# A change to a kernel

A Trainium2 kernel in raw Bass. Each change is traced through the code before it is run; then its result is given, and at the end why.

## The inputs

The reference program's inputs, by name, type and shape:

~~~text
x: float32 [16, 128, 256]
ctx_2048: float32 [16, 128, 256]
g_xattn: float32 [2]
g_ffn: float32 [2]
L0_xattn_Wq: float32 [256, 256]
L0_xattn_bq: float32 [256]
L0_xattn_Wkv: float32 [256, 512]
L0_xattn_bkv: float32 [512]
L0_xattn_Wp: float32 [256, 256]
L0_xattn_bp: float32 [256]
L0_ffn_w_norm: float32 [256]
L0_ffn_w_router: float32 [256, 32]
L0_ffn_w_gate: float32 [32, 256, 176]
L0_ffn_w_up: float32 [32, 256, 176]
L0_ffn_w_down: float32 [32, 176, 256]
L0_ffn_sw_gate: float32 [256, 704]
L0_ffn_sw_up: float32 [256, 704]
L0_ffn_sw_down: float32 [704, 256]
L0_ffn_w_shared_gate: float32 [256, 1]
L1_xattn_time_decay: float32 [256]
L1_xattn_time_first: float32 [256]
L1_ffn_gate_w: float32 [256, 8]
L1_ffn_w_gate: float32 [8, 256, 176]
L1_ffn_w_up: float32 [8, 256, 176]
L1_ffn_w_down: float32 [8, 176, 256]
L1_ffn_sw_gate: float32 [256, 352]
L1_ffn_sw_up: float32 [256, 352]
L1_ffn_sw_down: float32 [352, 256]
~~~

## The kernel

This version passes the check below. Parts that the changes do not touch are left out, as marked.

~~~python
from contextlib import ExitStack
import numpy as np
import concourse.bass as bass
from concourse import mybir
ALU = mybir.AluOpType
ACT = mybir.ActivationFunctionType
AX = mybir.AxisListType
F32 = mybir.dt.float32
BF16 = mybir.dt.bfloat16
F16 = mybir.dt.float16
U8 = mybir.dt.uint8
U16 = mybir.dt.uint16
U32 = mybir.dt.uint32
ds = bass.ds
P = 128
# ... lines 16 to 19 left out
def program(nc, a, out, stop=None):
    x, ctx_in = a["x"], a["ctx_2048"]
    B, T, C = x.shape
    NT = B
    NTOK = NT * T
    H = 16
    HD = C // H
    CK = C // P
# ... lines 28 to 35 left out
    G = 4
    NG = NT // G
    assert T == P and F0 == F1 and CK == 2 and NTOK == 2048
    ROW = C + 3 * K0
# ... lines 40 to 47 left out
    with ExitStack() as whole:
# ... lines 49 to 53 left out
        bank = whole.enter_context(nc.psum_tensor("bank", [P, 8, 512], F32))
        def flat(b0, b1):
            return bank[:, b0:b1, :].rearrange("p b n -> p (b n)")
        x_sb = sb("x_sb", [P, NT, C])
        ctxT = sb("ctxT", [P, CK, NTOK])
        ident = sb("ident", [P, P])
# ... lines 60 to 63 left out
        tgates = sb("tgates", [P, 4])
        stats = sb("stats", [P, NT, 6])
        mv = sb("mv", [P, NT, 2])
# ... lines 67 to 80 left out
        s_wf, s_wn, s_wr = sem("ffn0_weights_loaded"), sem("ffn0_norm_loaded"), sem("ffn0_router_loaded")
# ... lines 82 to 86 left out
        late_sems = ("turned_outputs", "outputs_copied", "projections", "projections_added", "group_statistics", "deviations",
                     "rows_normalised", "turned_rows", "rows_copied", "router_products", "logits_copied", "exponents_ready",
# ... lines 89 to 91 left out
        sm_ = {n: sem("f0_" + n) for n in late_sems}
        mix_sems = ("pool_steps", "fades_spread", "starts_ready", "numbers_ready", "destinations_ready", "rows_copied", "keys_normalised",
                    "keys_turned", "mixed_ready", "mixed_turned", "rows_normalised", "rows_turned", "exponentials", "mixed_added",
# ... lines 95 to 107 left out
        rows0 = qspace[:, 0:NT * ROW].rearrange("p (t c) -> p t c", c=ROW)
# ... lines 109 to 111 left out
        before, every = sb("before", [P, P], BF16), sb("every", [P, P], BF16)
# ... lines 113 to 116 left out
        dev, rec, nm = sb("dev", [P, 2, NT]), sb("rec", [P, 2, NT]), sb("nm", [P, 2, NT])
        xa, xb = sb("xa", [P, NT]), sb("xb", [P, NT])
        def tiles(g):
            return range(g * G, (g + 1) * G)
        with ExitStack() as attention:
# ... lines 122 to 129 left out
            NHEAD = NT * H
            NBLK = NHEAD * NBLOCK
            NUNIT = 2 * NHEAD
            query2 = sa("query2", [P, 2, H, P], BF16)
            top = sa("top", [P, NBLK])
            shift = sa("shift", [P, NHEAD])
            bias = sa("bias", [P, NHEAD])
# ... lines 137 to 147 left out
            s_unit, s_exp = sem("score_units_ready"), sem("exponentials_finished")
# ... lines 149 to 156 left out
            def half(n):
                return slice(KB * (n % 2), KB * (n % 2) + KB)
# ... lines 159 to 161 left out
            group_of = [(0, 2), (2, 2)] + [(n, 4) for n in range(4, NHEAD, 4)]
# ... lines 163 to 166 left out
            def fill_maxima(pe, block, count):
                for b in range(block, min(block + count, NBLK)):
# ... lines 169 to 180 left out
                    if k == 2 and b >= 12:
                        pe.wait_ge(s_q2[t % 2], 32 * (t // 2 + 1))
                        q, rows = query2[:, t % 2, h, :], slice(0, P)
                    else:
                        q, rows = qT_all[half(h), h // 2, t * P:(t + 1) * P], half(h)
                    pe.matmul(bank[:, k, :], q, kT[rows, h // 2, kb * 512:(kb + 1) * 512], start=True, stop=True).then_inc(s_blk, 1)
                return min(block + count, NBLK)
            def fill_unit(pe, u):
                if u >= NUNIT:
# ... lines 190 to 194 left out
                if u >= 2:
                    pe.wait_ge(s_exp, u - 1)
# ... lines 197 to 201 left out
            def sum_values(pe, step, count, u):
                for step in range(step, step + count):
                    m, r = divmod(step, NT)
                    t, h = divmod(m, H)
                    if m >= NHEAD or u < NUNIT and m + BEHIND + (2 if h == 0 else 1) > u // 2:
                        return step
                    if r == 0:
                        if m == 0:
                            pe.wait_ge(sq_["copies_ready"], scalar_count["turned values", 3])
                        pe.wait_ge(s_wide, m + 1)
                        if h == 0 and t > 0:
                            pe.wait_ge(s_ofree, t)
                    mm = pe.matmul(bank[:, 7, h * HD:(h + 1) * HD], weight[:, m % 3, r // 2, :, r % 2], v_sb[:, r, h * HD:(h + 1) * HD],
                                   start=(r == 0), stop=(r == NT - 1))
                    if r == NT - 1:
                        mm.then_inc(s_val, 1)
                return step + 1
            def turn_outputs(pe, g, b):
                for c in range(CK):
# ... lines 221 to 233 stand in the diff
                    block = fill_maxima(pe, block, 2)
                    u = fill_unit(pe, u)
                    block = fill_maxima(pe, block, 1)
                    step = sum_values(pe, step, 9, u)
# ... lines 238 to 240 left out
                    step = sum_values(pe, step, 9, u)
                    u = fill_unit(pe, u)
                    step = sum_values(pe, step, 9, u)
                def unit_and_values():
                    nonlocal u, step
                    u = fill_unit(pe, u)
                    step = sum_values(pe, step, 9, u)
                unit_and_values()
                unit_and_values()
                pe.wait_ge(s_max, NRED)
                turn_outputs(pe, 0, 0)
                unit_and_values()
# ... lines 253 to 279 stand in the diff
                return instruction.then_inc(sm_["vector_steps"], 1)
            def settled(ve):
                ve.wait_ge(sm_["vector_steps"], vector_steps["n"])
            def add_projection(ve, g, banks, halves=(0, 1)):
                for k in [k for half in halves for k in (2 * half, 2 * half + 1)]:
                    t = g * G + k
                    if k % 2 == 0:
                        ve.wait_ge(sm_["projections"], 2 * g + k // 2 + 1)
                    m = ve.scalar_tensor_tensor(x_sb[:, t, :], bank[:, banks[k // 2], (k % 2) * C:(k % 2 + 1) * C], tgates[:, 0:1], x_sb[:, t, :],
                                                ALU.mult, ALU.add)
                    if k % 2:
                        m.then_inc(sm_["projections_added"], 1)
            def group_statistics(ve, g):
                ve.wait_ge(sm_["projections_added"], 2 * (g + 1))
                for t in tiles(g):
                    m = ve.bn_stats(stats[:, t, :], x_sb[:, t, :])
                step_of(ve, m)
                settled(ve)
# ... lines 298 to 303 stand in the diff
                ve.wait_ge(s_rnv, t + 1)
                ve.wait_ge(s_val, H * (t + 1))
                ve.tensor_tensor(attn[:, t, :].rearrange("p (h d) -> p h d", h=H),
                                 bank[:, 7, 0:C].rearrange("p (h d) -> p h d", h=H),
                                 rnorm[:, t % 2, :].unsqueeze(2).broadcast_to([P, H, HD]), ALU.mult).then_inc(s_ofree, 1)
            def take_maxima(ve, r):
# ... lines 310 to 319 left out
                if r in tile_end and tile_end[r] < NT - 1:
                    finish_tile(ve, tile_end[r])
            def attention_vector(ve):
                def copy_outputs(g):
                    ve.wait_ge(sm_["turned_outputs"], g + 1)
                    if g >= 2:
                        ve.wait_ge(sm_["projections"], 2 * (g - 1))
# ... lines 327 to 331 left out
                step_of(ve, ve.tensor_copy(rows0[:, :, EPAY[1]:EPAY[2]], token_f[:]))
                copy_outputs(0)
                copy_outputs(1)
                add_projection(ve, 0, (2, 2))
                copy_outputs(2)
# ... lines 337 to 344 stand in the diff
                    ac.wait_ge(s_bias, group_index[n] + 1)
                    if n >= BYTES:
                        ac.wait_ge(s_turn[(n - BYTES) % 3], 16 * ((n - BYTES) // 3 + 1))
                    if h == 0 and t >= 2:
                        ac.wait_ge(s_rn, t - 1)
                    for u in range(2):
                        ac.wait_ge(s_unit, 2 * n + u + 1)
                        ac.activation(weight8[:, n % BYTES, u * 1024:(u + 1) * 1024], unit[u], ACT.Exp, bias=bias[:, n:n + 1],
                                      scale=sq_all[:, n:n + 1], accum_out=norm[:, t % 2, h, u:u + 1]).then_inc(s_exp, 1)
            def pad_queries(sp, t):
                for parity in range(2):
                    rows = slice(KB * parity, KB * parity + KB)
                    sp.dma_start(query2[rows, t % 2, parity:H:2, :], qT_all[rows, :, t * P:(t + 1) * P]).then_inc(s_q2[t % 2], 16)
            def attention_sync(sp):
                stores = [(table[512 * r:512 * (r + 1), :].rearrange("(p f) c -> p f c", p=P), width)
                          for table, width in ((answered, C), (dispatched1, ROW1)) for r in range(table.shape[0] // 512)]
                for n in range(NHEAD):
                    t, h = divmod(n, H)
                    if h == 1 and t + 1 < NT:
                        if t > 0:
                            sp.wait_ge(s_max, last_reduction(NBLOCK * H * t - 1) + 1)
                            sp.wait_ge(s_exp, 2 * H * t)
# ... lines 367 to 372 left out
                    sp.wait_ge(s_exp, 2 * n + 2)
# ... lines 374 to 383 left out
            def attention_pool(po):
                make_biases(po, 1)
                make_biases(po, 2)
                for n in range(NHEAD):
# ... lines 388 to 392 left out
                    if n in (9, 13, 17, 21):
                        g = (n - 9) // 4
                        po.tensor_tensor(x_sb[:, g * G:(g + 1) * G, :], x_sb[:, g * G:(g + 1) * G, :], bp_all[:].unsqueeze(1).broadcast_to([P, G, C]), ALU.add)
# ... lines 396 to 398 left out
                    if h == H - 1:
                        if t >= 2:
                            po.wait_ge(s_ofree, t - 1)
                        po.wait_ge(s_exp, 2 * (n + 1))
                        po.tensor_tensor(rnorm[:, t % 2, :], norm[:, t % 2, :, 0], norm[:, t % 2, :, 1], ALU.add).then_inc(s_rn, 1)
            with ExitStack() as prepare:
# ... lines 405 to 428 left out
                scalar_count = counted(("context", 0), ("context", 1), ("deviations", 0), ("normalised", 0), ("deviations", 1), ("high parts", 0),
                                       ("context", 3), ("context", 2), ("middle parts", 0), ("values", 0), ("high parts", 1), ("values", 3),
                                       ("deviations", 2), ("rows", 0), ("middle parts", 1), ("normalised", 1), ("values", 2), ("deviations", 3),
# ... lines 432 to 451 left out
                def widened(scales):
                    return scales.unsqueeze(2).broadcast_to([P, G * H, HD])
                def prepare_sync(sp):
                    def fetch_x(g):
                        sp.dma_start(x_sb[:, g * G:(g + 1) * G, :], xr[:, g * G:(g + 1) * G, :]).then_inc(s_x[g], 16)
# ... lines 457 to 474 left out
                    with nc.allow_non_contiguous_dma(reason="256 biases or weights, one per partition, and one column"):
# ... lines 476 to 481 left out
                        sp.dma_start(wrt[:, :, E0:E0 + 1], a["L0_ffn_w_shared_gate"].rearrange("(c p) n -> p c n", p=P)).then_inc(s_wr, 16)
                        sp.dma_start(decay[:], a["L1_xattn_time_decay"].rearrange("(c p) -> p c", p=P)).then_inc(s_td, 16)
                        sp.dma_start(u_first[:], a["L1_xattn_time_first"].rearrange("(c p) -> p c", p=P)).then_inc(s_td, 16)
                    sp.dma_start(wrt[:, :, 0:E0], a["L0_ffn_w_router"].rearrange("(c p) n -> p c n", p=P)).then_inc(s_wr, 16)
# ... lines 486 to 503 left out
                def prepare_tensor(pe):
                    def turn_context(g, b):
                        pe.wait_ge(s_ctx[g], 16)
                        for c in range(CK):
                            for k in range(G):
                                mm = pe.transpose(bank[:, b + c, k * P:(k + 1) * P], ctx_sb[:, g * G + k, c * P:(c + 1) * P], ident[:])
                        mm.then_inc(s_prep_tensor, 1)
                    def turn_rows(g, b):
                        pe.wait_ge(s_prep_scalar, scalar_count["normalised", g])
                        for c in range(CK):
                            for k in range(G):
                                mm = pe.transpose(bank[:, b + c, k * P:(k + 1) * P], xn[:, k, c * P:(c + 1) * P], ident[:])
                        mm.then_inc(s_prep_tensor, 1)
                    def project(which, rows, w, b):
                        for pair in range(2):
                            pe.matmul(bank[:, b + pair, :], bias_ones[:], bias_parts[:, which:which + 1, :].broadcast_to([96, 2, C]),
# ... lines 520 to 538 left out
                    def turn_values(c, half, b):
                        view = bank[:, b, :].bitcast(BF16)
                        for k in range(NT // 2):
                            r = NT // 2 * half + k
# ... lines 543 to 562 left out
                    turn_rows(0, 2)
# ... lines 564 to 572 left out
                    turn_rows(1, 0)
                    project_values(1, 4)
                    read(("keys read", 3))
                    turn_rows(2, 2)
                    project_queries(1, 0)
                    copied(("values", 1))
                    turn_rows(3, 4)
# ... lines 580 to 593 left out
                def prepare_vector(ve):
                    def statistics(g):
                        ve.wait_ge(s_x[g], 16)
                        for t in tiles(g):
                            m = ve.bn_stats(stats[:, t, :], x_sb[:, t, :])
                        step(m)
                        settle()
                        for t in tiles(g):
                            m = ve.bn_aggr(mv[:, t, :], stats[:, t, :])
                        m.then_inc(s_prep_vector, 1)
                    def inverses(g0, g1):
                        s = slice(g0 * G, g1 * G)
                        ve.wait_ge(s_prep_vector, vector_count["statistics", g1 - 1])
                        ve.wait_ge(s_prep_scalar, scalar_count["deviations", g0])
                        step(ve.reciprocal(rstd[:, s], std[:, s]))
                        settle()
                        ve.scalar_tensor_tensor(nmr[:, s], mv[:, s, 0], -1.0, rstd[:, s], ALU.mult, ALU.mult).then_inc(s_prep_vector, 1)
                    def step(instruction):
                        return step_of(ve, instruction)
                    def settle():
                        settled(ve)
# ... lines 615 to 639 left out
                    def split_last():
                        buffer = split[keys_split_in[3][0]]
                        ve.wait_ge(s_prep_scalar, scalar_count["middle parts", 3])
                        for k in range(G):
                            n = slice(k * H, (k + 1) * H)
# ... lines 645 to 740 left out
                def prepare_scalar(ac):
                    def normalise(g):
                        ac.wait_ge(s_prep_vector, vector_count["inverses", g])
                        if g > 0:
                            ac.wait_ge(s_prep_tensor, tensor_count["rows", g - 1])
                        for k in range(G):
                            t = g * G + k
                            m = ac.activation(xn[:, k, :], x_sb[:, t, :], ACT.Identity, bias=nmr[:, t:t + 1], scale=rstd[:, t:t + 1])
                        m.then_inc(s_prep_scalar, 1)
# ... lines 750 to 752 left out
                    def root(g0, g1):
                        s = slice(g0 * G, g1 * G)
                        ac.wait_ge(s_prep_vector, vector_count["statistics", g1 - 1])
                        ac.activation(std[:, s], mv[:, s, 1], ACT.Sqrt, bias=eps_ln[:], scale=1.0).then_inc(s_prep_scalar, 1)
# ... lines 757 to 770 left out
                    def triple(g):
# ... lines 772 to 774 left out
                        ac.copy(split[buffer][:, :, :, 0:3 * HD].rearrange("p t h (r d) -> p (t h) r d", r=3),
                                qint[:].unsqueeze(2).broadcast_to([P, G * H, 3, HD])).then_inc(s_prep_scalar, 1)
# ... lines 777 to 783 left out
                    def copy_values(n, c, half, b):
# ... lines 785 to 787 left out
                        ac.copy(v_sb[:, NT // 2 * half:NT // 2 * (half + 1), c * P:(c + 1) * P],
# ... lines 789 to 794 left out
                    normalise(0)
# ... lines 796 to 806 left out
                    normalise(1)
# ... lines 808 to 811 left out
                    normalise(2)
# ... lines 813 to 815 left out
                    normalise(3)
# ... lines 817 to 826 left out
                    ac.activation(tgates[:], gates[:], ACT.Tanh).then_inc(s_prep_scalar, 1)
# ... lines 828 to 830 left out
                def prepare_pool(po):
                    def step(instruction):
                        steps["n"] += 1
                        return instruction.then_inc(sq_["pool_steps"], 1)
                    def settle():
                        po.wait_ge(sq_["pool_steps"], steps["n"])
                    def negate(g):
                        s = slice(g * G * H, (g + 1) * G * H)
# ... lines 839 to 846 left out
                    step(po.memset(ident[:], 0.0))
                    settle()
                    step(po.affine_select(out=ident[:], in_=ident[:], compare_op=ALU.not_equal, fill=1.0, base=0, pattern=[[-1, P]],
                                          channel_multiplier=1))
                    settle()
                    po.tensor_copy(ident_b[:], ident[:]).then_inc(sq_["constants_ready"], 1)
# ... lines 853 to 877 left out
                    step(po.tensor_scalar(bp_all[:], bp_all[:], tgates[:, 0:1], None, ALU.mult))
# ... lines 879 to 897 left out
        with ExitStack() as ffn:
# ... lines 899 to 945 left out
            def shared_answers_tensor(pe, i, g, k0=0, k1=G):
                pe.wait_ge(sm_["hidden_ready"], NW0 * (i + 1))
                if i == 0:
                    pe.wait_ge(sm_["projections_added"], 2 * NG)
# ... lines 950 to 971 left out
            def shared_answers_vector(ve, i, g, k0=0, k1=G):
                for k in range(k0, k1):
# ... lines 974 to 976 left out
                    ve.scalar_tensor_tensor(x_sb[:, t, :], bank[:, 6 + k % 2, 0:C], sgate[:, t:t + 1], x_sb[:, t, :],
# ... lines 978 to 996 left out
            def front_sync(sp):
# ... lines 998 to 1005 left out
                for g in range(NG):
                    sp.wait_ge(sm_["destinations_ready"], g + 1)
                    sp.dma_start(kept[P * (1 + g * G):P * (1 + (g + 1) * G), :].rearrange("(t p) c -> p t c", p=P),
                                 rows0[:, g * G:(g + 1) * G, :]).then_inc(s_kept, 16)
# ... lines 1010 to 1014 left out
                sp.wait_ge(sm_["projections_added"], 2 * NG)
# ... lines 1016 to 1018 left out
            def front_pool(po):
# ... lines 1020 to 1026 left out
                for g in range(NG):
                    po.wait_ge(sm_["choices_marked"], g + 1)
                    if g >= 2:
                        po.wait_ge(sm_["table_products"], g - 1)
                    for k in range(G):
                        n = slice(k * K0, (k + 1) * K0)
# ... lines 1033 to 1046 stand in the diff
                        pe.wait_ge(sm_["logits_copied"], g)
                    for k in range(G):
                        t = g * G + k
                        for c in range(CK):
                            mm = pe.matmul(bank[:, 2, k * (E0 + 1):(k + 1) * (E0 + 1)], xT[:, c, t * P:(t + 1) * P], wrt[:, c, :],
                                           start=c == 0, stop=c == CK - 1)
                    mm.then_inc(sm_["router_products"], 1)
                def places(g):
# ... lines 1055 to 1059 left out
                    for t in range(g * G + G - 1):
                        first = max(t + 1 - g * G, 0)
                        mm = pe.matmul(at[:, first * E0:], every[:], mask[:, t:t + 1, :].broadcast_to([P, G - first, E0]), start=False,
                                       stop=t == g * G + G - 2)
                    mm.then_inc(sm_["places_counted"], 1)
                def fill_table(g):
                    pe.wait_ge(sm_["slots_numbered"], 4 + 5 * (g + 1))
                    pe.wait_ge(sm_["slots_marked"], g + 1)
                    if g == 0:
                        pe.wait_ge(sm_["projections_added"], 2 * NG)
                    for n in range(G * K0):
                        mm = pe.matmul(bank[:, 7, 0:2 * E0], marked[g % 2][:, n, :], numbered[g % 2][:, n, :, :].rearrange("p a e -> p (a e)"),
                                       start=g == 0 and n == 0, stop=g == NG - 1 and n == G * K0 - 1)
                    mm.then_inc(sm_["table_products"], 1)
                def hidden0(i, c0, c1):
# ... lines 1075 to 1098 stand in the diff
                router(3)
                hidden0(0, 2, 3)
                fill_table(1)
                places(3)
                fill_table(2)
# ... lines 1104 to 1107 left out
            def front_scalar(ac):
# ... lines 1109 to 1111 left out
                def deviations(g0, g1, logs):
                    s = slice(g0 * G, g1 * G)
                    ac.wait_ge(sm_["group_statistics"], g1)
                    ac.activation(dev[:, 0, s], mv[:, s, 1], ACT.Ln, bias=eps_ln[:], scale=1.0).then_inc(sm_["scale_logs"], 1)
                    ac.activation(dev[:, 1, s], mv[:, s, 1], ACT.Ln, bias=eps_both[:], scale=1.0 + RMS_EPS).then_inc(sm_["scale_logs"], 1)
                    ac.wait_ge(sm_["scale_logs"], logs)
                    ac.activation(rec[:, :, s], dev[:, :, s], ACT.Exp, scale=-0.5).then_inc(sm_["deviations"], g1 - g0)
                def copy_rows(g):
                    ac.wait_ge(sm_["turned_rows"], g + 1)
                    for c in range(CK):
                        m = ac.activation(xT[:, c, g * 512:(g + 1) * 512], bank[:, 4 + c, :], ACT.Copy, scale=wnp[:, c:c + 1])
                    m.then_inc(sm_["rows_copied"], 1)
                def copy_logits(g):
                    ac.wait_ge(sm_["router_products"], g + 1)
                    ac.copy(lg[:, g, :, :].rearrange("p k e -> p (k e)"), bank[:, 2, 0:G * (E0 + 1)]).then_inc(sm_["logits_copied"], 1)
                def exponentials(g):
                    ac.wait_ge(sm_["exponents_ready"], g + 1)
                    ac.activation(ex[:, g, :, :], ex[:, g, :, :], ACT.Exp).then_inc(sm_["router_exponentials"], 1)
                def residuals(g):
                    ac.wait_ge(sm_["rows_normalised"], g + 1)
                    for t in tiles(g):
# ... lines 1133 to 1147 stand in the diff
                copy_rows(2)
                shared_scalar(ac, 0, 0, 1)
                ac.preload_act_table_set(LOGS)
                copy_logits(2)
# ... lines 1152 to 1155 left out
                copy_logits(3)
                exponentials(3)
                shared_scalar(ac, 0, 2, 3)
                residuals(3)
                shared_scalar(ac, 0, 3, 6)
            def front_vector(ve):
                def step(instruction):
# ... lines 1163 to 1181 stand in the diff
                    for k in range(G):
                        m = ve.max(top8[:, g * G + k, :], lg[:, g, k, 0:E0])
                    step(m)
                    step(ve.tensor_scalar(ex[:, g, :, E0 + K0], lg[:, g, :, E0], -1.0, 87.0, ALU.mult, ALU.min))
# ... lines 1186 to 1189 left out
                    ve.tensor_tensor(ex[:, g, :, 0:E0], lg[:, g, :, 0:E0], top8[:, s, 0:1].broadcast_to([P, G, E0]), ALU.subtract)
                    ve.tensor_tensor(ex[:, g, :, E0:E0 + K0], top8[:, s, 0:K0], top8[:, s, 0:1].broadcast_to([P, G, K0]),
                                     ALU.subtract).then_inc(sm_["exponents_ready"], 1)
                    settle()
                    step(ve.tensor_scalar(rows0[:, s, EPAY[0]:EPAY[1]], idx8[:, s, 0:K0], 1.0, None, ALU.add))
# ... lines 1195 to 1197 left out
                    step(ve.tensor_tensor(hot[:, g % 2, :, :].rearrange("p (t k) e -> p t k e", k=K0),
                                          number1[:].unsqueeze(1).unsqueeze(1).broadcast_to([P, G, K0, E0]),
                                          rows0[:, s, EPAY[0]:EPAY[1]].unsqueeze(3).broadcast_to([P, G, K0, E0]), ALU.is_equal))
# ... lines 1201 to 1204 left out
                def place(g):
                    s = slice(g * G, (g + 1) * G)
                    ve.wait_ge(sm_["places_counted"], g + 1)
                    at = bank[:, 3, 0:G * E0].rearrange("p (t e) -> p t e", e=E0)
                    ve.tensor_tensor(picked[:].rearrange("p (t k) e -> p t k e", k=K0), hot[:, g % 2, :, :].rearrange("p (t k) e -> p t k e", k=K0),
                                     at.unsqueeze(2).broadcast_to([P, G, K0, E0]), ALU.mult).then_inc(sm_["places_taken"], 1)
# ... lines 1211 to 1220 left out
                    step(ve.tensor_scalar(share[:, s], share[:, s], tgates[:, 2:3], None, ALU.mult))
                    step(ve.tensor_scalar(sgate[:, s], sgate[:, s], tgates[:, 2:3], None, ALU.mult))
                    settle()
                    ve.tensor_tensor(rows0[:, s, EPAY[2]:EPAY[3]], ex[:, g, :, E0:E0 + K0], share[:, s].unsqueeze(2).broadcast_to([P, G, K0]),
                                     ALU.mult).then_inc(sm_["destinations_ready"], 1)
                def mark_slots(g):
# ... lines 1227 to 1231 left out
                    ve.tensor_tensor(marked[g % 2], slot_b[:].unsqueeze(1).broadcast_to([P, G * K0, P]),
                                     at.unsqueeze(2).broadcast_to([P, G * K0, P]), ALU.is_equal).then_inc(sm_["slots_marked"], 1)
                def take_table():
                    ve.wait_ge(sm_["table_products"], NG)
                    step(ve.tensor_scalar(tile_f[:], bank[:, 7, 0:E0], float(P), None, ALU.mult))
                    settle()
                    ve.tensor_tensor(source[:], tile_f[:], bank[:, 7, E0:2 * E0], ALU.add).then_inc(sm_["rows_chosen"], 1)
                def hidden0(i, c0, c1):
# ... lines 1240 to 1256 stand in the diff
                choose(2)
                mark_slots(1)
                place(2)
                hidden0(0, 1, 2)
# ... lines 1261 to 1273 left out
            with ExitStack() as experts:
# ... lines 1275 to 1294 left out
                def experts_tensor(pe):
                    def turn_rows(e):
                        pe.wait_ge(s_er[e % RING], 16 * (e // RING + 1))
                        if e >= 2:
                            pe.wait_ge(sx_["rows_scaled"], e - 1)
                        for c in range(CK):
                            mm = pe.transpose(bank[:, e % 2, c * P:(c + 1) * P], erow[:, e % RING, c * P:(c + 1) * P], ident[:])
                        mm.then_inc(sx_["rows_turned"], 1)
# ... lines 1303 to 1311 left out
                    def turn_hidden(e):
# ... lines 1313 to 1315 left out
                        for c in range(2):
                            mm = pe.transpose(bank[0:FC, 4 + e % 2, c * P:(c + 1) * P], eh[:, e % 2, c * FC:(c + 1) * FC], ident[:])
# ... lines 1318 to 1326 left out
                    turn_rows(0)
                    for e in range(E0 + 2):
                        if e + 1 < E0:
                            turn_rows(e + 1)
# ... lines 1331 to 1364 left out
                def experts_vector(ve):
                    def read_payload(e):
                        ve.wait_ge(s_er[e % RING], 16 * (e // RING + 1))
                        pay = erow[:, e % RING, EPAY[0]:EPAY[1]].unsqueeze(1).broadcast_to([P, 2, K0])
# ... lines 1369 to 1416 left out
            with ExitStack() as mixing:
# ... lines 1418 to 1438 left out
                with ExitStack() as keys:
# ... lines 1440 to 1471 left out
                    def mixing_pool(po):
# ... lines 1473 to 1485 left out
                        po.tensor_copy(rows0[:, :, C + K1:C + 2 * K1], place_i[:]).then_inc(mx_["pool_steps"], 1)
# ... lines 1487 to 1490 left out
                        po.tensor_scalar(rows0[:, :, C + K1:C + 2 * K1], rows0[:, :, C + K1:C + 2 * K1], -FAR, None, ALU.add).then_inc(mx_["numbers_ready"], 1)
                        for g in range(NG):
                            dispatch(po, g)
                    def dispatch(po, g):
                        po.wait_ge(mx_["destinations_ready"], g + 1)
                        for t in tiles(g):
                            for k in range(K1):
                                po.indirect_dma_start(out=dispatched1, out_offset=bass.IndirectOffsetOnAxis(ap=put1[:, t, k:k + 1], axis=0),
                                                      in_=rows0[:, t, 0:ROW1], in_offset=None, bounds_check=ROWS1 - 1,
                                                      oob_is_err=False).then_inc(s_scatter1, 16)
                    def second_hidden_tensor(pe, g, c):
                        n, w = NG * NW0 + NW1 * g + c, WID1[c]
                        pe.wait_ge(mx_["rows_copied"], g + 1)
# ... lines 1504 to 1519 left out
                    def mixing_tensor(pe):
                        def turn_keys(g):
                            pe.wait_ge(mx_["keys_normalised"], g + 1)
                            for c in range(CK):
                                for k in range(G):
                                    mm = pe.transpose(bank[:, 4 + c, k * P:(k + 1) * P], rows0[:, g * G + k, c * P:(c + 1) * P], ident[:])
                            mm.then_inc(mx_["keys_turned"], 1)
                        def turn_mixed(g):
                            pe.wait_ge(mx_["mixed_ready"], g + 1)
                            for k in range(G):
                                for c in range(CK):
                                    mm = pe.transpose(bank[:, 2 + k // 2, (k % 2) * C + c * P:(k % 2) * C + (c + 1) * P], y[:, g % 2, c, k * P:(k + 1) * P], ident[:])
                            mm.then_inc(mx_["mixed_turned"], 1)
                        def turn_rows(g):
                            pe.wait_ge(mx_["rows_normalised"], g + 1)
                            for c in range(CK):
                                for k in range(G):
                                    mm = pe.transpose(bank[:, 4 + c, k * P:(k + 1) * P], rows0[:, g * G + k, c * P:(c + 1) * P], ident[:])
                            mm.then_inc(mx_["rows_turned"], 1)
# ... lines 1539 to 1545 left out
                        def router(g, answers_taken):
                            pe.wait_ge(mx_["rows_copied"], g + 1)
                            pe.wait_ge(sm_["shared_answers_added"], answers_taken)
                            if g > 0:
                                pe.wait_ge(mx_["places_copied"], 1 if g < 3 else 2)
                            else:
                                pe.wait_ge(s_v1, 16 * (3 + NW1))
                            for k in range(G):
                                t = g * G + k
                                for c in range(CK):
                                    mm = pe.matmul(bank[:, 6, k * E1:(k + 1) * E1], xT[:, c, t * P:(t + 1) * P], w1r[:, c, :], start=c == 0, stop=c == CK - 1)
                            mm.then_inc(mx_["router_products"], 1)
                        def places(g, answers_taken):
# ... lines 1559 to 1566 left out
                            pe.matmul(at, every[:], region[:].unsqueeze(1).broadcast_to([P, G, E1]), start=True, stop=False)
                            for t in range(g * G + G - 1):
                                first = max(t + 1 - g * G, 0)
                                pe.matmul(at[:, first * E1:], every[:], mask1[:, t:t + 1, :].broadcast_to([P, G - first, E1]), start=False, stop=False)
# ... lines 1571 to 1603 left out
                        turn_rows(0)
                        answers0(3, 3)
                        router(0, 15)
# ... lines 1607 to 1614 left out
                        turn_rows(1)
                        router(1, 17)
# ... lines 1617 to 1625 left out
                        turn_rows(2)
                        router(2, 19)
# ... lines 1628 to 1635 left out
                        turn_rows(3)
                        second_hidden_tensor(pe, 2, 2)
                        router(3, 23)
# ... lines 1639 to 1649 left out
                    def mixing_scalar(ac):
# ... lines 1651 to 1654 left out
                        def scales(g, name):
                            s = slice(g * G, (g + 1) * G)
                            ac.wait_ge(mx_[name + "_statistics"], g + 1)
                            ac.activation(std[:, s], mv[:, s, 1], ACT.Ln, bias=eps_ln[:], scale=1.0).then_inc(mx_["logs"], 1)
                            ac.wait_ge(mx_["logs"], count("logs"))
                            ac.activation(rstd[:, s], std[:, s], ACT.Exp, scale=-0.5).then_inc(mx_[name + "_scales"], 1)
                        def normalise(g, name, signal):
                            ac.wait_ge(mx_[name + "_offsets"], g + 1)
                            for t in tiles(g):
                                m = ac.activation(rows0[:, t, 0:C], x_sb[:, t, :], ACT.Identity, bias=nmr[:, t:t + 1], scale=rstd[:, t:t + 1])
                            m.then_inc(mx_[signal], 1)
# ... lines 1666 to 1684 left out
                        def copy_rows(g):
                            ac.wait_ge(mx_["rows_turned"], g + 1)
                            ac.copy(xT[:, :, g * 512:(g + 1) * 512], flat(4, 6).rearrange("p (c n) -> p c n", c=CK)).then_inc(mx_["rows_copied"], 1)
                        def copy_logits(g):
                            ac.wait_ge(mx_["router_products"], g + 1)
                            ac.copy(lg1[:, g * G:(g + 1) * G, :].rearrange("p k e -> p (k e)"), bank[:, 6, 0:G * E1]).then_inc(mx_["logits_copied"], 1)
# ... lines 1691 to 1695 left out
                        def router_exponentials(g):
                            s = slice(g * G, (g + 1) * G)
# ... lines 1698 to 1721 left out
                        normalise(0, "first", "keys_normalised")
                        normalise(1, "first", "keys_normalised")
# ... lines 1724 to 1734 left out
                        normalise(0, "second", "rows_normalised")
                        copy_rows(0)
                        scales(2, "first")
                        copy_logits(0)
                        silu1(0, 0)
                        normalise(2, "first", "keys_normalised")
# ... lines 1741 to 1748 left out
                        normalise(1, "second", "rows_normalised")
                        router_exponentials(0)
                        copy_rows(1)
                        copy_logits(1)
                        inverse(2)
                        normalise(3, "first", "keys_normalised")
# ... lines 1755 to 1759 left out
                        normalise(2, "second", "rows_normalised")
# ... lines 1761 to 1764 left out
                        copy_logits(2)
# ... lines 1766 to 1769 left out
                        normalise(3, "second", "rows_normalised")
# ... lines 1771 to 1776 left out
                        copy_logits(3)
# ... lines 1778 to 1782 left out
                    def mixing_vector(ve):
                        done = {"n": 0}
                        def step(instruction):
                            done["n"] += 1
                            return instruction.then_inc(mx_["vector_steps"], 1)
                        def settle():
                            ve.wait_ge(mx_["vector_steps"], done["n"])
                        def statistics(g, name):
                            for t in tiles(g):
                                m = ve.bn_stats(stats[:, t, :], x_sb[:, t, :])
                            step(m)
                            settle()
                            for t in tiles(g):
                                m = ve.bn_aggr(mv[:, t, :], stats[:, t, :])
                            m.then_inc(mx_[name + "_statistics"], 1)
                        def combine(g):
# ... lines 1799 to 1801 left out
                            for k in range(K0):
                                settle()
                                m = ve.tensor_tensor(x_sb[:, g * G:(g + 1) * G, :], x_sb[:, g * G:(g + 1) * G, :],
# ... lines 1805 to 1810 left out
                        def offsets(g, name):
                            s = slice(g * G, (g + 1) * G)
                            ve.wait_ge(mx_[name + "_scales"], g + 1)
                            ve.wait_ge(mx_[name + "_statistics"], g + 1)
                            ve.scalar_tensor_tensor(nmr[:, s], mv[:, s, 0], -1.0, rstd[:, s], ALU.mult, ALU.mult).then_inc(mx_[name + "_offsets"], 1)
# ... lines 1816 to 1849 left out
                        def add_mixed(g):
                            ve.wait_ge(mx_["mixed_turned"], g + 1)
                            for k in range(G):
                                t = g * G + k
                                m = ve.scalar_tensor_tensor(x_sb[:, t, :], bank[:, 2 + k // 2, (k % 2) * C:(k % 2 + 1) * C], tgates[:, 1:2], x_sb[:, t, :],
# ... lines 1855 to 1858 left out
                        def choose(g):
                            s = slice(g * G, (g + 1) * G)
                            ve.wait_ge(mx_["logits_copied"], g + 1)
                            for t in tiles(g):
# ... lines 1863 to 1865 left out
                            for t in tiles(g):
                                m = ve.max_index(best_i[:, t, :], best[:, t, :], lg1[:, t, :])
                            step(m)
                            ve.tensor_tensor(ex1[:, s, :], best[:, s, :], best[:, s, 0:1].broadcast_to([P, G, E1]), ALU.subtract).then_inc(mx_["exponents_ready"], 1)
                            settle()
                            step(ve.tensor_scalar(rows0[:, s, C:C + K1], best_i[:, s, 0:K1], 1.0, None, ALU.add))
# ... lines 1872 to 1874 left out
                            step(ve.tensor_tensor(hot1[:, g % 2, :, :].rearrange("p (t k) e -> p t k e", k=K1),
                                                  kind1[:].unsqueeze(1).unsqueeze(1).broadcast_to([P, G, K1, E1]),
                                                  rows0[:, s, C:C + K1].unsqueeze(3).broadcast_to([P, G, K1, E1]), ALU.is_equal))
# ... lines 1878 to 1881 left out
                        def place(g):
                            s, sk_ = slice(g * G, (g + 1) * G), slice(g * G * K1, (g + 1) * G * K1)
                            ve.wait_ge(mx_["places_copied"], g + 1)
                            ve.tensor_tensor(picked1[:].rearrange("p (t k) e -> p t k e", k=K1), hot1[:, g % 2, :, :].rearrange("p (t k) e -> p t k e", k=K1),
                                             at1[:, g % 2, :].rearrange("p (t e) -> p t e", e=E1).unsqueeze(2).broadcast_to([P, G, K1, E1]),
# ... lines 1887 to 1936 left out
                        def second_answers(g, k0, k1):
                            ve.wait_ge(mx_["rows_normalised"], g + 1)
# ... lines 1939 to 2039 left out
                with ExitStack() as experts1:
# ... lines 2041 to 2051 left out
                    def experts1_sync(sp):
# ... lines 2053 to 2069 left out
                        for g in range(NG):
                            sp.wait_ge(sx_["groups_finished"], g + 1)
                            sp.dma_start(outr[:, g * G:(g + 1) * G, :], x_sb[:, g * G:(g + 1) * G, :]).then_inc(s_out, 16)
                        sp.wait_ge(s_out, 16 * NG)
                    def experts1_tensor(pe):
                        def turn_rows(b):
                            pe.wait_ge(s_er1[b % RING], rows1_fetched(b))
                            if b >= 2:
                                pe.wait_ge(sx_["rows_scaled"], E0 + b - 1)
                            for c in range(CK):
                                mm = pe.transpose(bank[:, b % 2, c * P:(c + 1) * P], erow1[:, (E0 + b) % RING, c * P:(c + 1) * P], ident[:])
                            mm.then_inc(sx_["rows_turned"], 1)
# ... lines 2082 to 2148 left out
                    def experts1_vector(ve):
# ... lines 2150 to 2179 left out
                        for g in range(NG):
                            ve.wait_ge(s_got[g], 32 * G)
                            s = slice(g * G, (g + 1) * G)
                            ve.tensor_tensor(x_sb[:, s, :], x_sb[:, s, :], got1_group(g, 0), ALU.add).then_inc(sx_["first_choices_added"], 1)
                            ve.wait_ge(sx_["first_choices_added"], g + 1)
                            ve.tensor_tensor(x_sb[:, s, :], x_sb[:, s, :], got1_group(g, 1), ALU.add).then_inc(sx_["groups_finished"], 1)
# ... lines 2186 to 2214 left out
~~~

## The check

Each version is built for the chip and then run in the instruction-level simulator with its race detector on. The run must end, and the outputs must be finite and agree with the reference within bounds. A version can fail by a data race, a semaphore race, a deadlock, NaN or inf, wrong values, a read of memory that it has not written, or a refusal by the build. The simulator fills memory that was never written with NaN and refuses most reads of bytes that still belong to an earlier tile. The race detector takes semaphore waits and drains, with what follows from them, as order. Queue order serves between TensorE's matmuls and transposes, except in the row-tile case below; on another engine it does not order a compute instruction's write after an earlier compute instruction's read, whatever the distance. It also counts as data races, when nothing orders them, two engines on one PSUM bank and 32-partition quadrant, reads included; two matmuls from different row tiles of one tiling mode into one bank and quadrant; and two Pool instructions in which different Q7 cores both read or both write the same 16 partitions, the cores being counted from each operand's start partition. A wait on an engine's compute instruction covers its earlier compute instructions. Most reads of SBUF or PSUM bytes last written under another tensor's name are refused, padding included.

## Change 1, to the kernel above

~~~diff
--- before.py
+++ after.py
@@ -221,13 +221,22 @@
                     for k in range(G):
                         mm = pe.transpose(bank[:, b + c, k * P:(k + 1) * P], attn[:, g * G + k, c * P:(c + 1) * P], ident[:])
                 mm.then_inc(sm_["turned_outputs"], 1)
-            def project_half(pe, g, half, b):
+            def project_half(pe, g, half, b, part=(0, 1)):
                 pe.wait_ge(sm_["outputs_copied"], g + 1)
-                for k in (2 * half, 2 * half + 1):
+                for k in [2 * half + i for i in part]:
                     for c in range(CK):
                         mm = pe.matmul(bank[:, b, (k % 2) * C:(k % 2 + 1) * C], aT[:, g % 2, c, k * P:(k + 1) * P], wp[:, c, :],
                                        start=c == 0, stop=c == CK - 1)
-                mm.then_inc(sm_["projections"], 1)
+                if 1 in part:
+                    mm.then_inc(sm_["projections"], 1)
+            def turn_normalised(pe, g):
+                if g > 0:
+                    pe.wait_ge(sm_["rows_copied"], g)
+                pe.wait_ge(sm_["rows_normalised"], g + 1)
+                for c in range(CK):
+                    for k in range(G):
+                        mm = pe.transpose(bank[:, 4 + c, k * P:(k + 1) * P], rows0[:, g * G + k, c * P:(c + 1) * P], ident[:])
+                mm.then_inc(sm_["turned_rows"], 1)
             def attention_tensor(pe):
                 block, u, step = LEAD, 0, 0
                 while block < NBLK:
@@ -253,27 +262,32 @@
                 unit_and_values()
                 pe.wait_ge(sm_["outputs_copied"], 1)
                 turn_outputs(pe, 1, 0)
-                project_half(pe, 0, 0, 2)
+                for half in range(2):
+                    if half > 0:
+                        pe.wait_ge(sm_["projections_added"], 1)
+                    for part in range(2):
+                        unit_and_values()
+                        project_half(pe, 0, half, 2, (part,))
                 unit_and_values()
-                unit_and_values()
-                pe.wait_ge(sm_["projections_added"], 1)
-                project_half(pe, 0, 1, 2)
                 pe.wait_ge(sm_["outputs_copied"], 2)
                 turn_outputs(pe, 2, 0)
-                unit_and_values()
-                unit_and_values()
                 pe.wait_ge(sm_["projections_added"], 2)
-                project_half(pe, 1, 0, 2)
-                unit_and_values()
+                for part in range(2):
+                    unit_and_values()
+                    project_half(pe, 1, 0, 2, (part,))
+                while u < NUNIT:
+                    unit_and_values()
                 pe.wait_ge(sm_["projections_added"], 3)
                 project_half(pe, 1, 1, 2)
-                unit_and_values()
+                step = sum_values(pe, step, 9, u)
                 pe.wait_ge(sm_["projections_added"], 4)
                 project_half(pe, 2, 0, 2)
-                unit_and_values()
+                step = sum_values(pe, step, 9, u)
+                pe.wait_ge(s_exp, NUNIT)
+                turn_normalised(pe, 0)
                 project_half(pe, 2, 1, 0)
-                while u < NUNIT or step < NT * NHEAD:
-                    unit_and_values()
+                while step < NT * NHEAD:
+                    step = sum_values(pe, step, 9, u)
             vector_steps = {"n": 0}
             def step_of(ve, instruction):
                 vector_steps["n"] += 1
@@ -298,6 +312,19 @@
                 for t in tiles(g):
                     m = ve.bn_aggr(mv[:, t, :], stats[:, t, :])
                 m.then_inc(sm_["group_statistics"], 1)
+            def normalise(ve, g):
+                s = slice(g * G, (g + 1) * G)
+                ve.wait_ge(sm_["deviations"], g + 1)
+                ve.wait_ge(sm_["group_statistics"], g + 1)
+                settled(ve)
+                step_of(ve, ve.scalar_tensor_tensor(nm[:, :, s], mv[:, s, 0].unsqueeze(1).broadcast_to([P, 2, G]), -1.0, rec[:, :, s], ALU.mult, ALU.mult))
+                step_of(ve, ve.tensor_scalar(xa[:, s], rec[:, 0, s], tgates[:, 2:3], 1.0, ALU.mult, ALU.add))
+                settled(ve)
+                step_of(ve, ve.tensor_scalar(xb[:, s], nm[:, 0, s], tgates[:, 2:3], None, ALU.mult))
+                for t in tiles(g):
+                    m = ve.tensor_scalar(rows0[:, t, 0:C], x_sb[:, t, :], rec[:, 1, t:t + 1], nm[:, 1, t:t + 1], ALU.mult, ALU.add)
+                settled(ve)
+                m.then_inc(sm_["rows_normalised"], 1)
             def finish_tile(ve, t):
                 ve.wait_ge(s_rn, t + 1)
                 ve.reciprocal(rnorm[:, t % 2, :], rnorm[:, t % 2, :]).then_inc(s_rnv, 1)
@@ -337,8 +364,12 @@
                 group_statistics(ve, 0)
                 add_projection(ve, 1, (2, 2))
                 group_statistics(ve, 1)
+                normalise(ve, 0)
                 add_projection(ve, 2, (2, 0))
                 group_statistics(ve, 2)
+                normalise(ve, 1)
+                finish_tile(ve, NT - 1)
+                normalise(ve, 2)
             def attention_scalar(ac):
                 for n in range(NHEAD):
                     t, h = divmod(n, H)
@@ -1033,14 +1064,6 @@
                         po.tensor_scalar(numbered[g % 2][:, n, 0, :], hot[:, g % 2, n, :], float(g * G + k + 1), None, ALU.mult).then_inc(sm_["slots_numbered"], 1)
                     po.tensor_scalar(numbered[g % 2][:, :, 1, :], hot[:, g % 2, :, :], lane[:, 0:1], None, ALU.mult).then_inc(sm_["slots_numbered"], 1)
             def front_tensor(pe):
-                def turn_rows(g):
-                    if g > 0:
-                        pe.wait_ge(sm_["rows_copied"], g)
-                    pe.wait_ge(sm_["rows_normalised"], g + 1)
-                    for c in range(CK):
-                        for k in range(G):
-                            mm = pe.transpose(bank[:, 4 + c, k * P:(k + 1) * P], rows0[:, g * G + k, c * P:(c + 1) * P], ident[:])
-                    mm.then_inc(sm_["turned_rows"], 1)
                 def router(g):
                     pe.wait_ge(sm_["rows_copied"], g + 1)
                     if g > 0:
@@ -1075,24 +1098,22 @@
                     shared_hidden_tensor(pe, i, i, c0, c1)
                 def answers0(i):
                     shared_answers_tensor(pe, i, i)
-                pe.wait_ge(s_exp, NUNIT)
-                turn_rows(0)
+                pe.wait_ge(s_wr, 32)
+                router(0)
                 pe.wait_ge(s_ofree, NT)
                 pe.wait_ge(sm_["projections_added"], 6)
                 turn_outputs(pe, 3, 0)
-                pe.wait_ge(s_wr, 32)
-                router(0)
-                turn_rows(1)
+                turn_normalised(pe, 1)
                 project_half(pe, 3, 0, 6)
                 project_half(pe, 3, 1, 7)
                 places(0)
                 router(1)
-                turn_rows(2)
+                turn_normalised(pe, 2)
                 pe.wait_ge(s_wf, 64)
                 hidden0(0, 0, 1)
                 places(1)
                 router(2)
-                turn_rows(3)
+                turn_normalised(pe, 3)
                 hidden0(0, 1, 2)
                 places(2)
                 fill_table(0)
@@ -1133,15 +1154,16 @@
                         m = ac.activation(x_sb[:, t, :], x_sb[:, t, :], ACT.Identity, bias=xb[:, t:t + 1], scale=xa[:, t:t + 1])
                     m.then_inc(sm_["residuals_ready"], 1)
                 ac.wait_ge(s_wn, 16)
-                deviations(0, 3, 2)
-                residuals(0)
+                deviations(0, 2, 2)
                 copy_rows(0)
+                deviations(2, 3, 4)
+                copy_logits(0)
                 copy_outputs(3)
-                copy_logits(0)
                 exponentials(0)
                 copy_rows(1)
+                residuals(0)
                 residuals(1)
-                deviations(3, 4, 4)
+                deviations(3, 4, 6)
                 copy_logits(1)
                 residuals(2)
                 exponentials(1)
@@ -1163,19 +1185,6 @@
                     return step_of(ve, instruction)
                 def settle():
                     settled(ve)
-                def normalise(g):
-                    s = slice(g * G, (g + 1) * G)
-                    ve.wait_ge(sm_["deviations"], g + 1)
-                    ve.wait_ge(sm_["group_statistics"], g + 1)
-                    settle()
-                    step(ve.scalar_tensor_tensor(nm[:, :, s], mv[:, s, 0].unsqueeze(1).broadcast_to([P, 2, G]), -1.0, rec[:, :, s], ALU.mult, ALU.mult))
-                    step(ve.tensor_scalar(xa[:, s], rec[:, 0, s], tgates[:, 2:3], 1.0, ALU.mult, ALU.add))
-                    settle()
-                    step(ve.tensor_scalar(xb[:, s], nm[:, 0, s], tgates[:, 2:3], None, ALU.mult))
-                    for t in tiles(g):
-                        m = ve.tensor_scalar(rows0[:, t, 0:C], x_sb[:, t, :], rec[:, 1, t:t + 1], nm[:, 1, t:t + 1], ALU.mult, ALU.add)
-                    settle()
-                    m.then_inc(sm_["rows_normalised"], 1)
                 def choose(g):
                     s = slice(g * G, (g + 1) * G)
                     ve.wait_ge(sm_["logits_copied"], g + 1)
@@ -1240,17 +1249,13 @@
                     shared_hidden_vector(ve, i, c0, c1)
                 def answers0(i):
                     shared_answers_vector(ve, i, i)
-                normalise(0)
-                normalise(1)
-                normalise(2)
-                finish_tile(ve, NT - 1)
                 ve.wait_ge(s_ofree, NT)
                 choose(0)
                 place(0)
                 add_projection(ve, 3, (6, 7))
                 group_statistics(ve, 3)
                 choose(1)
-                normalise(3)
+                normalise(ve, 3)
                 mark_slots(0)
                 place(1)
                 hidden0(0, 0, 1)
~~~

### Trace

1. The diff, in order:
 - `project_half` gains `part`, and `projections` rises only when part 1 is included. `turn_normalised` is the old `turn_rows` moved out (banks 4 and 5, `rows0`, `turned_rows`).
 - The tail of `attention_tensor` is reordered over banks 0, 1 and 2, with `s_exp >= NUNIT` and `turn_normalised(pe, 0)` moved into it.
 - `normalise` becomes a shared Vector function on `nm`, `xa`, `xb`, `rows0`.
 - `attention_vector` gains `normalise` 0 to 2 and `finish_tile(15)`.
 - `front_tensor` loses `turn_rows` and the `s_exp` wait, and `router(0)` moves ahead of the waits for `s_ofree` and `projections_added`.
 - `front_scalar` splits deviations into groups 0-1, 2 and 3, and moves `copy_logits(0)` and `residuals(0)`.
 - `front_vector` loses the moved calls.

2. Are the split projections counted correctly? For `(0,)`, k = 2·half and nothing is incremented. For `(1,)`, k = 2·half+1 and `projections` gains one. Group 0 ends at 2, group 1 at 4 and group 2 at 6. Both parts share bank 2 in columns 0:256 and 256:512. Each column group opens and closes its own accumulation before the other starts, and the Trainium skill's PSUM page says that start clears only bits, not data. The finished first half keeps its values.

3. Is bank 2 reused safely inside the tail? Half 0 of group 0 gives `projections` 1, and the Vector adds it, giving `projections_added` 1. The PE waits for 1 before half 1, for 2 before group 1 half 0, for 3 before group 1 half 1, and for 4 before `project_half(pe, 2, 0, 2)`. Each overwrite within the tail follows the Vector's read of the previous content.

4. Can the new Vector order deadlock? `normalise(ve, 0)` needs `deviations` 1. `deviations(0, 2, 2)` waits for `group_statistics` 2, which the Vector reaches just before `normalise(0)`. That needs `projections` 4, issued after all 512 units are filled. The Scalar can then finish its exponentials and proceed. The PE waits for `s_exp` 512 and `rows_normalised` 1, neither of which needs a later PE projection on the printed lines. The gates inside the left-out turning and widening lines cannot be traced here.

5. Next trips: after `normalise(0)` the Vector takes `projections` 5 and 6 through `add_projection(ve, 2, (2, 0))`, reaches `group_statistics` 3, then `normalise(1)` with `deviations` already 2. `finish_tile(15)` needs `s_val` 256, supplied by `while step < NT * NHEAD`, which has no wait on a later Vector step visible. `normalise(2)` needs `deviations` 3. The Scalar reaches `deviations(2, 3, 4)` after `copy_rows(0)`, whose `turned_rows` 1 the PE has given. No cycle is found. `scale_logs` rises by two per call, so the arguments 2, 4, 6 match.

6. Do the turned rows in banks 4 and 5 collide with exponentials? `pe.wait_ge(s_exp, NUNIT)` precedes `turn_normalised(pe, 0)`, so the last unit reads have completed. For g = 1, `rows_copied` 1 covers the Scalar's read of the first turned rows. This closes.

7. Does the earlier `normalise` overwrite `rows0` space still in use by queries? Its `deviations` wait follows all Scalar exponentials, and those follow all unit products. The query reads have ended. The moved in-place `residuals(0)` still waits for `rows_normalised` 1, whose increment comes after the reads of `x_sb` for that group; `settled` precedes the next use of `nm` and `xa`. Closed.

8. `router(0)` writes `bank[:, 2, k * (E0 + 1):...]`. What was last in bank 2? `project_half(pe, 2, 0, 2)` wrote columns 0:512 with tiles 8 and 9, giving `projections` 5. The Vector reads them in `add_projection(ve, 2, (2, 0))` for k = 0 and 1, incrementing `projections_added` to 5 after k = 1. In the old order `projections_added >= 6` stood before `router(0)`. In the new order that wait comes after it.

9. Does another wait carry that order? Following the PE from `project_half(pe, 2, 0, 2)`:
 - `s_exp` 512 comes from the Scalar, in attention.
 - `rows_normalised` 1 comes from `normalise(ve, 0)`, which precedes `add_projection(ve, 2, (2, 0))` on the Vector. It covers earlier instructions, not the bank 2 read after it.
 - `outputs_copied` 3 comes from `copy_outputs(2)`, earlier still.
 - In `sum_values` for t = 15, `s_ofree` 15 comes from `finish_tile(14)`, called inside `take_maxima`, before this tail. `s_wide` belongs to widening, whose body is left out. The printed Pool wait on `s_ofree` is at most 14.
 - `s_wr` 32 is the two early weight loads.
 - `rows_copied` 1 comes from `copy_rows(0)`. The Scalar has by then waited for `group_statistics` 2 and `turned_rows` 1. `group_statistics` 3, which would imply the add, is first awaited by the Scalar in the following `deviations(2, 3, 4)`.
 None implies `projections_added` 5. `router` itself waits for `logits_copied` only when g > 0.

10. Consequence: the Vector's read of bank 2 and the TensorE write by `router(0)` cover the same partitions and overlapping columns. In time the read may finish first, since the PE has the remaining value sums and the Scalar copy in between. That distance is not a semaphore order. The PSUM page also says two engines on one bank and quadrant must be kept apart by a guard, so disjoint columns would not help either.

11. Other banks: `project_half(pe, 2, 1, 0)` in bank 0 is read for `projections_added` 6, and `turn_outputs(pe, 3, 0)` still waits for 6. Bank 7 in `project_half(pe, 3, 1, 7)` follows `s_ofree` 16. Bank 6 is free after the exponentials. These close.

12. Weighing: counts and the visible waits allow progress, while bank 2 has a reader on the Vector and a writer on TensorE with no path between them. The missing order holds on every schedule. The forecast is a data race between `add_projection(ve, 2, (2, 0))`, first half, and `router(0)`; a hang through left-out widening lines is the lesser possibility.

Verdict before the run: it fails with a data race (chance of passing: 7 in 100).

### Result

The version failed with a data race.

~~~text
PsumBankConflict: PSUM bank conflict (core 0): PE WRITE(bank) and the earlier DVE READ(bank) both use PSUM bank 2, partitions 0-31, and nothing orders them: the earlier instruction is DVE instruction #931 and engine PE is only synchronized with DVE instructions through #929.
Prior Instruction I-10737 : DVE TensorScalarPtr out=[dt.float32@x_sb_set+2304:[[4096, 128], [1, 256]]] in=[dt.float32@bank_set+1280:[[4096, 128], [1, 256]], dt.float32@tgates_set:[[4, 128], [1, 1]], dt.float32@x_sb_set+2304:[[4096, 128], [1, 256]]] op0=AluOpType.mult reverse0=False op1=AluOpType.add reverse1=False apply_transpose=False is_tensor_scalar_addr=False is_scalar_tensor_tensor=True is_tensor_tensor_scan=False negate_second_output=False  update:S[f0_projections_added]++1
Current Instruction I-14368 :  PE Matmult wait:S[f0_rows_copied]>=1 out=[dt.float32@bank_set+1024:[[4096, 128], [1, 33]]] in=[dt.float32@wrt_set:[[66, 128], [1, 33]], dt.float32@xT_set:[[4096, 128], [1, 128]]] start_tensor_calc=True stop_tensor_calc=False tile_size=(128, 128) tile_position=(0, 0) 
~~~

## Trying a fix

Steps 8 to 10 found it: I-14368 is `router(0)` writing bank 2 with only `rows_copied` 1 behind it. I-10737, DVE instruction #931, is the tile 9 add that raises `projections_added` to 5; PE is synchronized only through #929. The repair tried here makes PE wait for that 5.

~~~diff
--- before.py
+++ after.py
@@ -1100,4 +1100,5 @@
                     shared_answers_tensor(pe, i, i)
                 pe.wait_ge(s_wr, 32)
+                pe.wait_ge(sm_["projections_added"], 5)
                 router(0)
                 pe.wait_ge(s_ofree, NT)
~~~

The fifth increment sits on the last Vector read of bank 2 and covers the tile 8 read before it. `add_projection(ve, 2, (2, 0))` needs only `projections` 5 for that half, already issued by TensorE, so the wait adds no visible cycle. The later wait for 6 still guards bank 0. No space changes. The main remaining risk is a second fault, hidden until now, in the reordered Scalar or Vector work. Chance of passing: 88 in 100.

The patched version passed the check.

The run confirms that one wait orders tile 9's read, and the tile 8 read before it, ahead of `router(0)`, and that no hidden fault or hang follows in the simulator; the patched version was not run on a chip. The patch cures the fault. It gives up only the overlap of `router(0)` with the first half of the group 2 add. Moving the existing wait for 6 above `router(0)` would also order them, but more strictly.

## Why change 1 failed

The rule is in the Trainium skill's PSUM page and in the check: TensorE and VectorE must be ordered per bank and quadrant, whatever the columns. Before the change, `pe.wait_ge(sm_["projections_added"], 6)` stood above `router(0)` and covered both halves of the group 2 add.

On a chip an overlap in time would raise `PSUM_COLLISION` and could spoil the read; a late tile 8 read could also meet overwritten logits columns. Whether the timing ever closes that gap is not run.

The trace in hindsight. The forecast was right, and by the true cause. Steps 8, 9 and 10 are the deciding ones, and they hold.

The overlapping columns of step 10 hold for tile 8's read, columns 0:256; the pair in the message is disjoint, 256:512 against 0:33.

Steps 4 and 5 left turning and widening gates open because their lines are left out. The patched version keeps this order of calls and adds one wait, so the hang named as the lesser possibility is settled in the simulator.

To carry over. When a PSUM access is moved ahead of a semaphore wait, list each other engine's last access, read or write, to the banks and quadrants it touches. Check that the order that remains reaches that very access, not merely an earlier instruction on the same engine.
